# A change to a kernel

A Trainium2 kernel in raw Bass. Each change is traced through the code before it is run; then its result is given, and at the end why.

## The inputs

From the reference program:

~~~python
kernel_name = 'mk_recurrent_d2_jaxref_r8_12aa4e'
~~~

The reference program's inputs, by name, type and shape:

~~~text
L0_attn_x: float32 [1, 2048, 128]
L0_attn_Wq: float32 [128, 128]
L0_attn_bq: float32 [128]
L0_attn_Wk: float32 [128, 32]
L0_attn_bk: float32 [32]
L0_attn_Wv: float32 [128, 32]
L0_attn_bv: float32 [32]
L0_attn_ln_g: float32 [128]
L0_attn_ln_b: float32 [128]
L0_attn_Wo: float32 [128, 128]
L0_attn_bo: float32 [128]
L0_ffn_gate_W: float32 [128, 8]
L0_ffn_W1: float32 [8, 128, 64]
L0_ffn_b1: float32 [8, 64]
L0_ffn_W2: float32 [8, 64, 128]
L0_ffn_b2: float32 [8, 128]
L0_ffn_Ws1: float32 [128, 64]
L0_ffn_bs1: float32 [64]
L0_ffn_Ws2: float32 [64, 128]
L0_ffn_bs2: float32 [128]
L0_ffn_route_scale: float32 []
L1_attn_Wq: float32 [128, 128]
L1_attn_bq: float32 [128]
L1_attn_Wk: float32 [128, 128]
L1_attn_bk: float32 [128]
L1_attn_Wv: float32 [128, 128]
L1_attn_bv: float32 [128]
L1_attn_Wo: float32 [128, 128]
L1_attn_bo: float32 [128]
L1_ffn_router_w: float32 [64, 128]
L1_ffn_w_gate: float32 [64, 128, 96]
L1_ffn_w_up: float32 [64, 128, 96]
L1_ffn_w_down: float32 [64, 96, 128]
L1_ffn_ws_gate_up: float32 [128, 192]
L1_ffn_ws_down: float32 [96, 128]
~~~

## The kernel

This version passes the check below. Parts that the changes do not touch are left out, as marked.

~~~python
import numpy as np
import concourse.bass as bass
from concourse import mybir
from contextlib import ExitStack
FP32 = mybir.dt.float32
BF16 = mybir.dt.bfloat16
I32 = mybir.dt.int32
U32 = mybir.dt.uint32
ALU = mybir.AluOpType
ACT = mybir.ActivationFunctionType
AX = mybir.AxisListType
P = 128
T = 2048
D = 128
NT = T // P
CH = 512
NC = T // CH
TPC = CH // P
H = 16
HD = D // H
KV0 = 4
NG = 4
HPG = H // NG
VW = HD + 1
E0, F0 = 8, 64
# ... lines 26 to 31 stand in the diff
NU = H * NC * MP
V2 = VW * VW
LN_EPS = 1e-5
MASKED = -1e30
YAT_TOP = 1.1
YAT_A = 2.1 * 2.1
YAT_B = 2 * 2.1 - YAT_TOP
IN_SHAPES = {
    "x": (T, D), "Wq0": (D, D), "bq0": (1, D), "Wk0": (D, KV0 * HD), "bk0": (1, KV0 * HD),
# ... lines 41 to 47 left out
def two_layers(nc, ins, out, scratch, lin):
    ctx = ExitStack()
    with ctx:
        def sb(name, shape, dt=FP32):
            return ctx.enter_context(nc.sbuf_tensor(name, shape, dt))
        def sem(name):
            return ctx.enter_context(nc.semaphore(name))
        bank = [ctx.enter_context(nc.psum_tensor(f"bank{i}", [P, CH], FP32)) for i in range(4)]
        pair_bank = [ctx.enter_context(nc.psum_tensor(f"pair_bank{i}", [P, 2, CH], FP32)) for i in range(2)]
        X = sb("X", [P, NT, D])
        XN = sb("XN", [P, NT, D])
        XNT = sb("XNT", [P, T])
        QFT = sb("QFT", [P, H // 2, T], BF16)
        KFT = sb("KFT", [P, H // 2, T], BF16)
        Q32 = sb("Q32", [P, NT, D])
        K32 = sb("K32", [P, NT, D])
        VA = sb("VA", [P, NT, H * VW + 32 - VW])
        WORK = sb("WORK", [P, 2, HPG * 2 * CH])
        SG = sb("SG", [P, NT, D])
        AO = Q32
        ident = sb("ident", [P, P])
# ... lines 69 to 75 stand in the diff
        st = sb("st", [P, NT, 6])
        mv = sb("mv", [P, NT, 2])
        nrm = sb("nrm", [P, 4, NT * H * 2])
        OT = nrm[:, 0:2, :]
# ... lines 80 to 94 left out
        wsgu, wsd = sb("wsgu", [D, 2 * F1]), sb("wsd", [F1, D])
        wgu0 = sb("wgu0", [D, 2 * 2 * JB * F1])
        G32 = sb("G32", [P, H * VW])
        GC = sb("GC", [1, H * VW])
        work = WORK[:, :, :].rearrange("p a b -> p (a b)")
# ... lines 100 to 113 left out
        xn = XN[:].rearrange("p t n -> p (t n)")
        split_rest = [XN[:, 0:2 * TPC, :], XNT[:, 0:2 * CH].rearrange("p (t n) -> p t n", n=D)]
        PW = work[:, 0:NPW * UB * CH].rearrange("p (b u n) -> p b u n", b=NPW, u=UB)
        NUM = work[:, NPW * UB * CH:].rearrange("p (t h n) -> p t h n", t=NT, h=H)
        DEN = nrm[:, 3, 0:NT * H].rearrange("p (t h) -> p t h", h=H)
        TS = nrm[0:V2, 0:2, :]
        a0, a1, a2 = np.cumsum([0, 2 * CH, 2 * TPC * V2]).tolist()
        UCOPY = XNT[:, a0:a1].rearrange("p (b n) -> p b n", b=2)
        TT = XNT[:, a1:a2].rearrange("p (b n) -> p b n", b=2)
        MM = xn[:, 0:2 * MP * V2].rearrange("p (b m n) -> p b m n", b=2, m=MP)
        MT = xn[:, 2 * MP * V2:3 * MP * V2].rearrange("p (m n) -> p m n", m=MP)
        LROW = iota[:, 0:H * V2].rearrange("p (h n) -> p h n", h=H)
        LG, RP, MK, EX = (work[:, (4 + i) * NT * E1:(5 + i) * NT * E1].rearrange("p (t e) -> p t e", t=NT) for i in range(4))
        MX8 = sb("MX8", [P, NT, 8])
        SC = work[0:E1, 0:T]
        IOD = work[0:E1, T:2 * T]
        TK = sb("TK", [E1, CAP])
# ... lines 131 to 146 stand in the diff
        def sems(*names):
            return {n: sem(n) for n in names}
        S = sems(
# ... lines 150 to 158 stand in the diff
                "staged", "dup_staged", "featT_psum", "qfeat_evac", "kfeat_evac",
                "scores", "probs", "sums", "sums_evac", "sumsT", "ao_ready", "lnT_psum", "lnT_ready",
                "y_psum", "y_used", "x_done")}
            for i in range(2)]
        F = sems("gates_psum", "sig_ready", "gates_ready", "gateT_psum", "gateT_ready", "h_psum", "h_act",
# ... lines 164 to 170 stand in the diff
                 "matrices", "combined")
        x_rows = ins["x"].rearrange("(t p) d -> p t d", p=P)
        out_rows = out.rearrange("(t p) d -> p t d", p=P)
        scratch_rows = scratch.rearrange("(t p) n -> p t n", p=P)
        wg_v = ins["w_gate"].rearrange("d (h j f) -> d h j f", h=2, j=NJ)
        wu_v = ins["w_up"].rearrange("d (h j f) -> d h j f", h=2, j=NJ)
        wd_v = ins["w_down"].rearrange("f (h j d) -> f h j d", h=2, j=NJ)
        NJB = NJ // JB
        WEIGHTS = [
            (wqkv0[:, 0:D], ins["Wq0"]), (wqkv0[:, D:D + 32], ins["Wk0"]), (wqkv0[:, D + 32:D + 64], ins["Wv0"]),
            (bqkv0[:, 0:D], ins["bq0"]), (bqkv0[:, D:D + 32], ins["bk0"]), (bqkv0[:, D + 32:D + 64], ins["bv0"]),
            (gate_w[:], ins["gate_W"]), (rscale[:], ins["route_scale"].to_broadcast([P, 1])),
# ... lines 183 to 196 left out
        def yat_units(c):
            return [[(2 * m, 0, CH), (2 * m + 1, CH, CH)] for m in range(NT // 2)]
        UNITS = [causal_units, yat_units]
        KSTEPS = [[(n, k) for n, (c, g) in enumerate(STEPS) for k in range(len(UNITS[l](c)))] for l in range(2)]
# ... lines 201 to 206 left out
        PIECES = (("logits", 0), ("logits", 1), ("values", 0), ("values", 1), ("logits", 2), ("values", 2),
                  ("logits", 3), ("values", 3))
        NPC = len(PIECES)
# ... lines 210 to 216 stand in the diff
        block = ctx.enter_context(nc.Block())
        @block.sync
        def _(sp):
            for c in range(NC):
                sp.dma_start(X[:, c * TPC:(c + 1) * TPC, :], x_rows[:, c * TPC:(c + 1) * TPC, :]).then_inc(x_in[c], 16)
            for dst, src in WEIGHTS:
                sp.dma_start(dst, src).then_inc(S["weights_in"], 16)
            sp.wait_ge(L[1]["xn_ready"], NC)
            sp.dma_start(scratch_rows[:, :, 0:D], XN[:, :, :]).then_inc(S["moe_rows_out"], 16)
            sp.wait_ge(R["route_ready"], 1)
            sp.dma_start(scratch_rows[:, :, D:D + E1], EX).then_inc(S["moe_rows_out"], 16)
            for b in range(NJB):
                if b >= len(wgu):
                    sp.wait_ge(R["gu_psum"], b - len(wgu) + 1)
                for h in range(2):
                    sp.dma_start(wgu[b % len(wgu)][:, 0, h], wg_v[:, h, b * JB:(b + 1) * JB, :]).then_inc(gu_in[b % len(wgu)], 16)
                    sp.dma_start(wgu[b % len(wgu)][:, 1, h], wu_v[:, h, b * JB:(b + 1) * JB, :]).then_inc(gu_in[b % len(wgu)], 16)
                if b >= len(wdn):
                    sp.wait_ge(R["y_psum"], b - len(wdn) + 1)
                for h in range(2):
                    sp.dma_start(wdn[b % len(wdn)][:, h], wd_v[:, h, b * JB:(b + 1) * JB, :]).then_inc(dn_in[b % len(wdn)], 16)
            sp.wait_ge(N1["g_ready"], 1)
            for h in range(H):
                sp.dma_start(lin[h:h + 1, 0:HD * VW].rearrange("a (i j) -> (a i) j", j=VW),
                             G32[h * HD:(h + 1) * HD, h * VW:(h + 1) * VW]).then_inc(S["linear_out"], 16)
            sp.dma_start(lin[:, HD * VW:V2].rearrange("h (a j) -> a h j", a=1), GC[:].rearrange("p (h j) -> p h j", j=VW)).then_inc(S["linear_out"], 16)
            sp.wait_ge(S["linear_out"], 16 * (H + 1))
            sp.wait_ge(R["onehot"], NT)
            sp.dma_start(LROW, lin.rearrange("(a h) n -> a h n", a=1).to_broadcast([P, H, V2])).then_inc(S["linear_in"], 16)
            for c in range(NC):
                sp.wait_ge(L[1]["x_done"], c + 1)
                sp.dma_start(out_rows[:, c * TPC:(c + 1) * TPC, :], X[:, c * TPC:(c + 1) * TPC, :]).then_inc(S["out_stored"], 16)
            sp.wait_ge(S["out_stored"], 16 * NC)
        @block.gpsimd
        def _(pool):
            n_pool = [0]
            def step(ins_):
                n_pool[0] += 1
                ins_.then_inc(S["pool_step"], 1)
                pool.wait_ge(S["pool_step"], n_pool[0])
            pool.memset(ident[:], 0.0)
# ... lines 258 to 261 left out
            pool.memset(ones_col[:], 1.0)
            pool.memset(gsel[:], 0.0)
            pool.memset(gateT, 0.0)
# ... lines 265 to 271 stand in the diff
                                   pattern=[[-1, P]], channel_multiplier=1)
            pool.affine_select(out=mask_qk[:], in_=mask_qk[:], compare_op=ALU.is_ge, fill=MASKED, base=0,
# ... lines 274 to 290 stand in the diff
                if l == 0:
                    for b in range(2):
                        last = pool.memset(KF[:, b, :, 0:nk * 64].rearrange("p t (h n) -> p t h n", n=64)[:, :, :, 0:2], 1.0)
                else:
# ... lines 295 to 297 left out
                    for _ in range(3):
                        bits = np.frombuffer(np.float32(rest).tobytes(), np.uint32)[0]
                        part = np.frombuffer(np.uint32(bits & 0xFFFF0000).tobytes(), np.float32)[0]
                        parts.append(float(part))
# ... lines 302 to 305 left out
            def duplicates(l):
                nk = H if l else KV0
                for c in range(NC):
                    pool.wait_ge(L[l]["staged"], c + 1)
                    q = QF[:, c % 2].rearrange("p t (h n) -> p (t h) n", n=64)
                    if l == 0:
                        pool.tensor_copy(q[:, :, 16:24], q[:, :, 8:16])
                        pool.tensor_copy(q[:, :, 32:40], q[:, :, 8:16])
                    pool.tensor_copy(q[:, :, 48:56], q[:, :, 24:32])
                    k = KF[:, c % 2, :, 0:nk * 64].rearrange("p t (h n) -> p t h n", n=64)
                    pool.tensor_copy(k[:, :, :, 24:32], k[:, :, :, 8:16])
                    pool.tensor_copy(k[:, :, :, 40:48], k[:, :, :, 8:16])
                    pool.tensor_copy(k[:, :, :, 48:56], k[:, :, :, 16:24]).then_inc(L[l]["dup_staged"], 1)
            init_stage(0)
            duplicates(0)
# ... lines 321 to 333 stand in the diff
            def pair_matrices(h):
                if h >= 1:
                    pool.wait_ge(Y["matrices"], h)
                if h >= 2:
                    pool.wait_ge(Y["sums"], NC * MP * (h - 1))
                V3 = VA[:, :, h * VW:(h + 1) * VW].rearrange("p (m b) j -> p m b j", b=2)
                K3 = K32[:, :, h * HD:(h + 1) * HD].rearrange("p (m b) i -> p m b i", b=2)
                m_ = MM[:, h % 2].rearrange("p m (i j) -> p m i j", j=VW)
                t_ = MT.rearrange("p m (i j) -> p m i j", j=VW)
                for b, dst in ((0, m_), (1, t_)):
                    pool.tensor_tensor(dst[:, :, 0:HD, :], V3[:, :, b, :].unsqueeze(2).to_broadcast([P, MP, HD, VW]),
                                       K3[:, :, 1 - b, :].unsqueeze(3).to_broadcast([P, MP, HD, VW]), ALU.mult)
                    last = pool.tensor_scalar(dst[:, :, HD, :], V3[:, :, b, :], YAT_TOP, None, ALU.mult)
                step(last)
                pool.tensor_tensor(MM[:, h % 2], MM[:, h % 2], MT, ALU.add).then_inc(Y["matrices"], 1)
            def combine(i):
# ... lines 350 to 362 left out
                pool.tensor_tensor(DEN[:, ts, h], t_[:, :, 0, HD], t_[:, :, HD, HD], ALU.add).then_inc(Y["combined"], 1)
# ... lines 364 to 370 left out
        def _(act):
            def norm(l):
                act.wait_ge(L[l]["var_ready"], 1)
                act.activation(nrm[:, 1, 0:NT], nrm[:, 0, 0:NT], ACT.Sqrt).then_inc(L[l]["std_ready"], 1)
                for c in range(NC):
                    act.wait_ge(L[l]["xnT_psum"], c + 1)
                    act.copy(XNT[:, c * CH:(c + 1) * CH], bank[c % 2][:]).then_inc(L[l]["xnT_ready"], 1)
            def evacuate_qkv(l, scale, nk, tiles, src_of, done):
                for t in tiles:
                    src = src_of(t)
# ... lines 381 to 383 left out
                    act.copy(VA[:, t, 0:nk * VW].rearrange("p (h n) -> p h n", n=VW)[:, :, 0:HD],
                             src[:, D + nk * HD:D + 2 * nk * HD].rearrange("p (h n) -> p h n", n=HD)).then_inc(L[l][done], 1)
            def evacuate_features(l, c):
                for t in range(c * TPC, (c + 1) * TPC):
                    act.wait_ge(L[l]["featT_psum"], t + 1)
                    src = pair_bank[t % 2][:, 0, :].bitcast(BF16).rearrange("p (a n) -> p a n", n=P)
                    act.copy(QFT[:, :, t * P:(t + 1) * P], src).then_inc(L[l]["qfeat_evac"], 1)
            def duplicates(c):
                act.wait_ge(L[1]["staged"], c + 1)
                q = QF[:, c % 2].rearrange("p t (h n) -> p (t h) n", n=64)
                act.copy(q[:, :, 16:24], q[:, :, 8:16])
                act.copy(q[:, :, 32:40], q[:, :, 8:16]).then_inc(N1["dup_queries"], 1)
# ... lines 396 to 401 left out
            for c in range(NC):
                act.wait_ge(F["gateT_psum"], c + 1)
                act.copy(gateT[0:E0, c * CH:(c + 1) * CH], bank[c % 2][0:E0, :]).then_inc(F["gateT_ready"], 1)
            def ffn_out(c):
                i = down_step(c)
                act.wait_ge(F["h_psum"], i + 1)
                act.copy(SG[:, c * TPC:(c + 1) * TPC, :], bank[i % 2][:].rearrange("p (t n) -> p t n", n=D)).then_inc(F["h_act"], 1)
# ... lines 409 to 419 left out
            def m_rows(n):
                c, g = STEPS[n]
                act.wait_ge(M["mT_psum"], n + 1)
                src = bank[3][:, :].bitcast(BF16).rearrange("p (a n) -> p a n", n=CH)
                act.copy(QFT[0:2, 2 * g:2 * g + 2, c * CH:(c + 1) * CH], src[0:2]).then_inc(M["m_rows_a"], 1)
# ... lines 425 to 438 left out
            def end_layer(l):
                for c in range(NC):
# ... lines 441 to 444 left out
                    else:
                        act.copy(XNT[:, c * CH:(c + 1) * CH], bank[c % 2][:]).then_inc(L[l]["lnT_ready"], 1)
            act.wait_ge(L[0]["ao_ready"], len(STEPS))
            act.activation(SG[:], SG[:], ACT.Silu).then_inc(F["ffn_silu"], 1)
            act.wait_ge(L[0]["ao_ready"], len(STEPS) + 1)
            act.activation(nrm[:, 1, 0:NT], nrm[:, 0, 0:NT], ACT.Sqrt).then_inc(L[0]["std_ready"], 1)
            end_layer(0)
            norm(1)
            for b in range(2):
                act.wait_ge(R["logits_psum"], b + 1)
                act.copy(LG[:, 8 * b:8 * b + 8, :], bank[b][:].rearrange("p (t e) -> p t e", e=E1)).then_inc(R["logits_evac"], 1)
            pair_side = lambda t: pair_bank[t % 2][:, 0, :]
            evacuate_qkv(1, 1.0, H, range(0, 8), pair_side, "even_evac")
# ... lines 458 to 473 stand in the diff
                    act.wait_ge(R["sh_ready"], NC)
# ... lines 475 to 484 stand in the diff
                act.activation(SG[:, t, :], bank[t % 2][:, 0:D], ACT.Silu).then_inc(R["z_silu"], 1)
            for c in range(NC):
                evacuate_features(1, c)
                if c + 2 < NC:
                    duplicates(c + 2)
            act.preload_act_table_set("natural_log_exp_and_others")
            def evacuate_pair_sums(i):
# ... lines 492 to 494 left out
                act.copy(TS[:, i % 2, :], bank[i % 2][0:V2, :]).then_inc(Y["sums_evac"], 1)
            def evacuate_transposed(i):
# ... lines 497 to 499 left out
                act.copy(TT[:, i % 2, :], bank[2 + i % 2][:, 0:TPC * V2]).then_inc(Y["sumsT_evac"], 1)
# ... lines 501 to 518 left out
        def _(dve):
            n_dve = [0]
            def step(ins_):
                n_dve[0] += 1
                ins_.then_inc(S["dve_step"], 1)
                dve.wait_ge(S["dve_step"], n_dve[0])
# ... lines 525 to 528 left out
            def refine(n, add):
                v, s, r, y = (nrm[:, i, 0:n] for i in range(4))
                step(dve.tensor_scalar(s, s, 1e-30, None, ALU.max))
                step(dve.reciprocal(r, s))
                step(dve.tensor_tensor(y, v, r, ALU.mult))
                step(dve.tensor_tensor(y, y, s, ALU.add))
                step(dve.tensor_scalar(y, y, 0.5, add, ALU.mult, ALU.add))
                step(dve.reciprocal(y, y))
# ... lines 537 to 543 left out
            def layernorm(l, src, dst, var_sem, std_wait, done_sem):
                step(dve.tensor_scalar(nrm[:, 0, 0:NT], mv[:, :, 1], LN_EPS, None, ALU.add))
                dve.sem_inc(var_sem, 1)
# ... lines 547 to 553 left out
            def evacuate_odd(l, scale, nk):
                for t in range(1, NT, 2):
                    src = bank[1]
# ... lines 557 to 559 left out
                    dve.tensor_copy(VA[:, t, 0:nk * VW].rearrange("p (h n) -> p h n", n=VW)[:, :, 0:HD],
                                    src[:, D + nk * HD:D + 2 * nk * HD].rearrange("p (h n) -> p h n", n=HD)).then_inc(L[l]["odd_evac"], 1)
# ... lines 562 to 581 left out
            def evacuate_kfeatures(l, nk, c):
                for t in range(c * TPC, (c + 1) * TPC):
                    dve.wait_ge(L[l]["featT_psum"], t + 1)
                    src = pair_bank[t % 2][:, 1, :].bitcast(BF16)[:, 0:nk * 64].rearrange("p (a n) -> p a n", n=P)
                    if l == 0:
                        dve.tensor_copy(KFT[0:64, 0:nk:2, t * P:(t + 1) * P], src[0:64])
                        dve.tensor_copy(KFT[64:128, 1:nk:2, t * P:(t + 1) * P], src[64:128]).then_inc(L[l]["kfeat_evac"], 1)
                    else:
                        dve.tensor_copy(KFT[:, 0:nk // 2, t * P:(t + 1) * P], src).then_inc(L[l]["kfeat_evac"], 1)
# ... lines 591 to 594 left out
            dve.wait_ge(S["consts"], 1)
            evacuate_odd(0, float(HD) ** -0.5, KV0)
            dve.wait_ge(F["sig_ready"], 1)
            dve.wait_ge(S["weights_in"], ALL_WEIGHTS)
# ... lines 599 to 610 left out
            dve.tensor_tensor(gatew[:], small[:, :, 16:24],
                              nrm[:, 1, 0:NT].unsqueeze(2).to_broadcast([P, NT, E0]), ALU.mult).then_inc(F["gates_ready"], 1)
            for c in range(NC):
                for m in range(NM - 1):
# ... lines 615 to 617 left out
                    dve.tensor_tensor(HT(c, m), HT(c, m), bank[2 + i % 2][:], ALU.mult).then_inc(F["h_gated"], 1)
# ... lines 619 to 622 left out
            def maxima(n, lo, hi):
                for i in range(lo, hi):
# ... lines 625 to 629 left out
                    dve.reduce_max(MX[:, n % 2, hd * TPC + qt, kc:kc + 1], bank[u % 2][:, 0:w], AX.X).then_inc(M["max_done"], 1)
            def minus_max(n):
# ... lines 632 to 643 left out
                src = bank[3][:, :].bitcast(BF16).rearrange("p (a n) -> p a n", n=CH)
                dve.tensor_copy(QFT[64:66, 2 * g:2 * g + 2, c * CH:(c + 1) * CH], src[64:66]).then_inc(M["m_rows_b"], 1)
# ... lines 646 to 650 left out
            def normalize(l, n):
                c, g = STEPS[n]
                dve.wait_ge(L[l]["sumsT"], n + 1)
                src = bank[3][:].rearrange("p (t h n) -> p t h n", t=TPC, n=32)
# ... lines 655 to 661 left out
                dve.tensor_tensor(dst, src[:, :, :, 0:HD], den.unsqueeze(3).to_broadcast([P, TPC, HPG, HD]),
                                  ALU.mult).then_inc(L[l]["ao_ready"], 1)
# ... lines 664 to 678 left out
            def add_branches(l, stride):
                for t in range(NT):
                    dve.wait_ge(L[l]["y_psum"], t + 1)
                    dve.tensor_tensor(AO[:, t, :], bank[2 + t % 2][:, 0:D], SG[:, t, :], ALU.mult).then_inc(L[l]["y_used"], 1)
                    dve.wait_ge(L[l]["y_used"], t + 1)
                    last = dve.tensor_tensor(X[:, t, :], X[:, t, :], AO[:, t, :], ALU.add)
# ... lines 685 to 689 left out
            layernorm(0, AO, AO, L[0]["ao_ready"], 2, L[0]["ao_ready"])
            dve.wait_ge(F["ffn_silu"], 1)
            add_branches(0, 0)
            dve.wait_ge(L[0]["x_done"], NC)
# ... lines 694 to 699 stand in the diff
            step(last)
            for t in range(NT):
                last = dve.match_replace(RP[:, t, :], MX8[:, t, :], LG[:, t, :], -3e38)
            step(last)
            dve.tensor_tensor(EX, LG, MX8[:, :, 0:1].to_broadcast([P, NT, E1]), ALU.subtract).then_inc(R["shifted"], 1)
            step(dve.tensor_tensor(MK, LG, RP, ALU.not_equal))
            dve.wait_ge(R["exp_ready"], 1)
            step(dve.tensor_tensor(EX, EX, MK, ALU.mult))
            step(dve.tensor_reduce(nrm[:, 0, 0:NT], EX, axis=AX.X, op=ALU.add))
            step(dve.reciprocal(nrm[:, 1, 0:NT], nrm[:, 0, 0:NT]))
            dve.tensor_tensor(EX, EX, nrm[:, 1, 0:NT].unsqueeze(2).to_broadcast([P, NT, E1]), ALU.mult).then_inc(R["route_ready"], 1)
            dve.wait_ge(S["iota_ready"], 1)
            step(dve.tensor_scalar(IOD, iota[0:E1, :], -1.0, float(T), ALU.mult, ALU.add))
            for c in range(NC):
                dve.wait_ge(R["maskT_psum"], c + 1)
# ... lines 715 to 756 stand in the diff
                    dve.wait_ge(R["y_psum"], b - 1)
# ... lines 758 to 764 stand in the diff
                step(dve.tensor_tensor(y, y, YS[:, 0, jb, :], ALU.subtract))
# ... lines 766 to 771 stand in the diff
                if t >= 2:
                    dve.wait_ge(R["z_psum"], t - 1)
                dve.tensor_tensor(OH[:, t % 2], TOK[:].unsqueeze(2).to_broadcast([P, NJ, P]),
                                   iota[:, t * P:(t + 1) * P].unsqueeze(1).to_broadcast([P, NJ, P]),
                                   ALU.is_equal).then_inc(R["onehot"], 1)
            dve.wait_ge(R["z_psum"], NT)
            for c in range(NC):
                evacuate_kfeatures(1, H, c)
                if c + 2 < NC:
                    split_features(1, H, c + 2)
            for u in range(NU):
# ... lines 783 to 785 left out
                dve.tensor_copy(UCOPY[:, u % 2, :], pair_bank[u % 2][:, 1, :]).then_inc(Y["copied"], 1)
                dve.wait_ge(Y["copied"], u + 1)
                dve.tensor_tensor(PW[:, (u // UB) % NPW, u % UB, :], pair_bank[u % 2][:, 0, :], UCOPY[:, u % 2, :],
                                  ALU.mult).then_inc(Y["product"], 1)
# ... lines 790 to 792 left out
            dve.tensor_tensor(AO[:].rearrange("p t (h n) -> p t h n", n=HD), NUM,
                              DEN.unsqueeze(3).to_broadcast([P, NT, H, HD]), ALU.mult).then_inc(L[1]["ao_ready"], 1)
            add_branches(1, 0)
        @block.tensor
        def _(pe):
# ... lines 798 to 801 left out
            def norm(l):
                for c in range(NC):
# ... lines 804 to 806 left out
                    transpose_tiles(XN, c, bank[c % 2]).then_inc(L[l]["xnT_psum"], 1)
            def project(l, w, b, n):
                pe.wait_ge(L[l]["xnT_ready"], NC)
                for t in range(NT):
                    if t >= 2 and l == 0:
                        pe.wait_ge(L[0]["even_evac" if t % 2 == 0 else "odd_evac"], t // 2)
                    elif t >= 2:
                        pe.wait_ge(L[1]["even_evac"], t - 1)
# ... lines 815 to 817 left out
            def features(l, nk, chunk):
                for t in range(chunk * TPC, (chunk + 1) * TPC):
                    pe.wait_ge(L[l]["dup_staged"], t // TPC + 2)
                    if l == 1:
                        pe.wait_ge(N1["dup_queries"], t // TPC + 1)
# ... lines 823 to 833 left out
            pe.wait_ge(S["consts"], 1)
            norm(0)
            pe.wait_ge(S["weights_in"], ALL_WEIGHTS)
# ... lines 837 to 840 left out
            pe.wait_ge(L[0]["even_evac"], NT // 2)
# ... lines 842 to 850 left out
            def hidden(c):
                for m in range(NM):
# ... lines 853 to 857 left out
                    pe.matmul(bank[i % 2][0:rows, :], w, XNT[:, c * CH:(c + 1) * CH], start=True, stop=True).then_inc(F["h_psum"], 1)
                    if m < NM - 1:
# ... lines 860 to 862 left out
                        pe.matmul(bank[2 + j % 2][:], gsel[:, m, :], gateT[:, c * CH:(c + 1) * CH], start=True, stop=True).then_inc(F["gsel_psum"], 1)
            def down(c):
# ... lines 865 to 868 left out
                for i in range(TPC):
                    t = c * TPC + i
                    o = bank[s_ % 2][:, i * D:(i + 1) * D]
                    cols = slice(i * P, (i + 1) * P)
# ... lines 873 to 1004 left out
            for t in range(NT):
                last = pe.matmul(bank[t // 8][:, (t % 8) * E1:(t % 8 + 1) * E1], XNT[:, t * P:(t + 1) * P], router[:], start=True, stop=True)
# ... lines 1007 to 1011 left out
            for c in range(NC):
                if c >= 2:
                    pe.wait_ge(R["score_ready"], c - 1)
# ... lines 1015 to 1040 stand in the diff
                for which in range(2):
                    for i in range(JB):
# ... lines 1043 to 1049 stand in the diff
                pe.wait_ge(dn_in[b % len(wdn)], 32 * (b // len(wdn) + 1))
                if b >= 2:
                    pe.wait_ge(R["y_split"], b - 1)
                for i in range(JB):
                    for half in range(2):
                        last = pe.matmul(bank[2 + b % 2][64 * half:64 * half + 64, i * D:(i + 1) * D],
# ... lines 1056 to 1077 stand in the diff
                    pe.wait_ge(R["z_silu"], t - 1)
                o = bank[t % 2][:, 0:D]
                pe.matmul(o, SHH[:, t * P:(t + 1) * P], wsd[:], start=True, stop=False)
                for j in range(NJ):
                    for part in range(3):
                        last = pe.matmul(o, OH[:, t % 2, j, :], YS[:, part, j, :], start=False, stop=j == NJ - 1 and part == 2)
                last.then_inc(R["z_psum"], 1)
            pe.wait_ge(R["z_silu"], NT)
            for c in range(NC):
                features(1, H, c)
# ... lines 1088 to 1129 left out
def kernel(**inputs):
# ... lines 1131 to 1162 left out
    scratch = nc.dram_tensor("token_rows", (T, D + E1), FP32, kind="Internal").ap()
    lin = nc.dram_tensor("linear_part", (H, V2), FP32, kind="Internal").ap()
# ... lines 1165 to 1167 left out
~~~

## The check

Each version is built for the chip and then run in the instruction-level simulator with its race detector on. The run must end, and the outputs must be finite and agree with the reference within bounds. A version can fail by a data race, a semaphore race, a deadlock, NaN or inf, wrong values, a read of memory that it has not written, or a refusal by the build. The simulator fills memory that was never written with NaN and refuses most reads of bytes that still belong to an earlier tile.

## Change 1, to the kernel above

~~~diff
--- before.py
+++ after.py
@@ -26,6 +26,9 @@
 E1, F1, TOPK, CAP = 64, 96, 8, 64
 NJ = E1 // 2
 JB = 4
+ROUNDS = CAP // 8
+EPT = P // 8
+QPR = E1 // EPT
 MP = NT // 2
 UB = 4
 NPW = 3
@@ -69,7 +72,10 @@
         identb = sb("identb", [P, P], BF16)
         mask_qk = sb("mask_qk", [P, P], BF16)
         mask_kq = sb("mask_kq", [P, P], BF16)
-        block_mask = sb("block_mask", [P, H, 1])
+        expert_row = sb("expert_row", [E1, EPT, 8])
+        expert_tile = sb("expert_tile", [E1, QPR])
+        row_expert = sb("row_expert", [P, EPT])
+        row_slot = sb("row_slot", [P, 8])
         ones = sb("ones", [1, CH])
         ones_col = sb("ones_col", [P, 1])
         iota = sb("iota", [P, T])
@@ -131,16 +137,21 @@
         TOK = sb("TOK", [P, NJ])
         IDX = sb("IDX", [P, NJ], I32)
         WS = sb("WS", [P, NJ])
+        WT = sb("WT", [E1, CAP])
+        AR = sb("AR", [E1, 2, EPT, 8])
+        WSEL = work[:, NJ * (D + E1):NJ * (D + E1) + ROUNDS * E1].rearrange("p (r q a) -> p r q a", r=ROUNDS, q=QPR)
+        YW = XNT[:, 2 * CH:3 * CH].rearrange("p (j n) -> p j n", n=D)
+        SQ = XNT[:, 3 * CH:4 * CH]
         GX = work[:, 0:NJ * (D + E1)].rearrange("p (j n) -> p j n", j=NJ)
         XBT = KFT[:, :, :].rearrange("p a b -> p (a b)").bitcast(FP32)[:, 0:NJ * P].rearrange("p (j n) -> p j n", j=NJ)
         YS = QFT[:, :, :].rearrange("p a b -> p (a b)")[:, 0:NJ * 3 * D].rearrange("p (k j n) -> p k j n", k=3, j=NJ)
         HH = XN[:].rearrange("p t n -> p (t n)")[0:F1, :].rearrange("p (b n) -> p b n", b=4)
-        SHH = nrm[:].rearrange("p a n -> p (a n)")[0:F1, :]
+        SHH = SG[:].rearrange("p t n -> p (t n)")[0:F1, :]
         later_oh = KFT[:, :, :].rearrange("p a b -> p (a b)").bitcast(FP32)[:, NJ * P:2 * NJ * P]
         later_qft = QFT[:, :, :].rearrange("p a b -> p (a b)").bitcast(FP32)[:, NJ * 3 * D // 2:]
         NGU, NDN = 2 * 2 * JB * F1, 2 * JB * D
         wgu = [m.rearrange("p (w h j f) -> p w h j f", w=2, h=2, j=JB) for m in (
-            wgu0[:], SG[:, JB:NT, :].rearrange("p t n -> p (t n)"), later_oh[:, 0:NGU], later_oh[:, NGU:2 * NGU])]
+            wgu0[:], later_oh[:, 0:NGU], later_oh[:, NGU:2 * NGU])]
         wdn = [m[0:F1].rearrange("p (h j n) -> p h j n", h=2, j=JB) for m in (
             later_qft[:, 0:NDN], later_qft[:, NDN:2 * NDN], later_oh[:, 2 * NGU:2 * NGU + NDN])]
         OH = KFT[:, :, :].rearrange("p a b -> p (a b)")[:, NJ * P * 2:NJ * P * 4].rearrange("p (b j n) -> p b j n", b=2, j=NJ)
@@ -150,9 +161,9 @@
             "x_in", "weights_in", "consts", "iota_ready", "dve_step", "pool_step", "out_stored",
             "moe_rows_out", "linear_out", "linear_in")
         x_in = [sem(f"x_in{c}") for c in range(NC)]
-        gu_in = [sem(f"gate_up_in{c}") for c in range(4)]
+        gu_in = [sem(f"gate_up_in{c}") for c in range(3)]
         dn_in = [sem(f"down_in{c}") for c in range(3)]
-        gath = [sem(f"gath{c}") for c in range(4)]
+        gathered = [sem(f"gathered{c}") for c in range(ROUNDS)]
         L = [
             {n: sem(f"l{i}_{n}") for n in (
                 "var_ready", "std_ready", "xn_ready", "xnT_psum", "xnT_ready", "proj_psum", "even_evac", "odd_evac",
@@ -164,7 +175,7 @@
                  "gsel_psum", "h_gated", "ffn_silu")
         M = sems("max_scores", "max_done", "minus_max", "mT_psum", "m_rows_a", "m_rows_b")
         R = sems("logits_psum", "logits_evac", "shifted", "exp_ready", "route_ready", "maskT_psum", "score_ready",
-                 "slots_ready", "slotT_psum", "idx_ready", "xbT_psum", "xbT_ready", "gu_psum", "silu_ready",
+                 "slots_ready", "slotT_psum", "idx_ready", "tok_psum", "wsel_ready", "wT_psum", "wT_ready", "ws_psum", "ws_ready", "xbT_psum", "xbT_ready", "gu_psum", "silu_ready",
                  "h_ready", "y_psum", "y_split", "onehot", "sh_psum", "sh_silu", "sh_ready", "z_psum", "z_silu")
         N1 = sems("dup_queries", "qk_sq", "qk_norm", "qk_scaled", "g_psum", "g_ready")
         Y = sems("distances", "copied", "product", "logs", "inverse", "sums", "sums_evac", "sumsT", "sumsT_evac",
@@ -210,7 +221,8 @@
         def maxima_after(n, piece):
             total, pieces = len(MAXIMA[n + 1]), NPC * (len(UNITS[0](STEPS[n][0])) - 1) + 2
             return min(total, (piece + 1) * total // pieces)
-        SPLIT_AFTER = (2, 5)
+        SPLIT_AFTER = (3, 5)
+        SQUARES_AFTER, SCALE_AFTER, LINEAR_AFTER = 0, 2, 4
         hidden_step = lambda c, m: NM * c + m + max(0, c - 1)
         down_step = lambda c: NM * min(c + 2, NC) + c
         H_STEPS = down_step(NC - 1) + 1
@@ -265,7 +277,10 @@
             pool.memset(gates[:], -1e30)
             pool.memset(MF[:], 0.0)
             pool.memset(KFT[:, 0:KV0, :].rearrange("p a n -> p (a n)").bitcast(FP32), 0.0)
-            pool.memset(block_mask[:], -1.0)
+            for m in (expert_row, row_slot):
+                pool.memset(m[:], 0.0)
+            for m in (expert_tile, row_expert):
+                pool.memset(m[:], 1.0)
             step(pool.memset(VA[:], 1.0))
             for m in (ident, identb):
                 pool.affine_select(out=m[:], in_=m[:], compare_op=ALU.not_equal, fill=1.0, base=0,
@@ -274,17 +289,31 @@
                                pattern=[[-1, P]], channel_multiplier=1)
             pool.affine_select(out=mask_kq[:], in_=mask_kq[:], compare_op=ALU.is_ge, fill=MASKED, base=0,
                                pattern=[[1, P]], channel_multiplier=-1)
-            step(pool.affine_select(out=block_mask[:, :, 0], in_=block_mask[:, :, 0], compare_op=ALU.is_ge, fill=0.0,
-                                    base=0, pattern=[[-HD, H]], channel_multiplier=1))
-            pool.affine_select(out=block_mask[:, :, 0], in_=block_mask[:, :, 0], compare_op=ALU.is_ge, fill=0.0,
-                               base=HD - 1, pattern=[[HD, H]], channel_multiplier=-1)
+            for q in range(QPR):
+                if q:
+                    step(last)
+                last = pool.affine_select(out=expert_row[:], in_=expert_row[:], compare_op=ALU.not_equal, fill=1.0, base=-EPT * q,
+                                          pattern=[[-1, EPT], [0, 8]], channel_multiplier=1)
+            pool.affine_select(out=expert_tile[:], in_=expert_tile[:], compare_op=ALU.is_ge, fill=0.0, base=0,
+                               pattern=[[-EPT, QPR]], channel_multiplier=1)
+            step(pool.affine_select(out=row_expert[:], in_=row_expert[:], compare_op=ALU.is_ge, fill=0.0, base=0,
+                                    pattern=[[-8, EPT]], channel_multiplier=1))
+            pool.affine_select(out=expert_tile[:], in_=expert_tile[:], compare_op=ALU.is_ge, fill=0.0, base=EPT - 1,
+                               pattern=[[EPT, QPR]], channel_multiplier=-1)
+            pool.affine_select(out=row_expert[:], in_=row_expert[:], compare_op=ALU.is_ge, fill=0.0, base=7,
+                               pattern=[[8, EPT]], channel_multiplier=-1)
+            for a in range(EPT):
+                if a:
+                    step(last)
+                last = pool.affine_select(out=row_slot[:], in_=row_slot[:], compare_op=ALU.not_equal, fill=1.0, base=-8 * a,
+                                          pattern=[[-1, 8]], channel_multiplier=1)
             gs = gsel[0:E0].rearrange("e m (h r) -> e (m h) r", h=2)
             pool.affine_select(out=gs, in_=gs, compare_op=ALU.not_equal, fill=1.0, base=0,
                                pattern=[[-1, E0], [0, F0]], channel_multiplier=1).then_inc(S["consts"], 1)
             def init_stage(l):
                 if l == 1:
                     pool.wait_ge(R["xbT_psum"], NJB)
-                    pool.wait_ge(R["sh_ready"], 1)
+                    pool.wait_ge(R["ws_ready"], 1)
                 step(pool.memset(work, 0.0))
                 qv = QF.rearrange("p b t (h n) -> p (b t h) n", n=64)
                 nk = H if l else KV0
@@ -321,13 +350,14 @@
             pool.wait_ge(F["h_act"], H_STEPS)
             pool.iota(iota[:], pattern=[[1, T]], base=0, channel_multiplier=0,
                       allow_small_or_imprecise_dtypes=True).then_inc(S["iota_ready"], 1)
-            pool.wait_ge(R["idx_ready"], 1)
             pool.wait_ge(S["moe_rows_out"], 32)
-            for j in range(NJ):
-                pool.indirect_dma_start(
-                    out=GX[:, j, :], out_offset=None, in_=scratch[:, :],
-                    in_offset=bass.IndirectOffsetOnAxis(ap=IDX[:, j:j + 1].bitcast(U32), axis=0),
-                ).then_inc(gath[j // (NJ // 4)], 16)
+            for r in range(ROUNDS):
+                pool.wait_ge(R["idx_ready"], r + 1)
+                for j in range(r * QPR, (r + 1) * QPR):
+                    pool.indirect_dma_start(
+                        out=GX[:, j, :], out_offset=None, in_=scratch[:, :],
+                        in_offset=bass.IndirectOffsetOnAxis(ap=IDX[:, j:j + 1].bitcast(U32), axis=0),
+                    ).then_inc(gathered[r], 16)
             init_stage(1)
             duplicates(1)
             pool.wait_ge(S["linear_in"], 16)
@@ -458,16 +488,19 @@
             act.wait_ge(R["shifted"], 1)
             act.activation(EX, EX, ACT.Exp).then_inc(R["exp_ready"], 1)
             evacuate_qkv(1, 1.0, H, range(8, NT), pair_side, "even_evac")
-            act.wait_ge(N1["qk_sq"], 1)
-            act.activation(nrm[:, 1, :], nrm[:, 0, :], ACT.Sqrt).then_inc(N1["qk_norm"], 1)
-            for b in range(NJB):
-                act.wait_ge(R["xbT_psum"], b + 1)
-                act.copy(XBT[:, b * JB:(b + 1) * JB, :].rearrange("p j n -> p (j n)"), bank[b % 2][:]).then_inc(R["xbT_ready"], 1)
-            for c in range(NC):
+            def shared_silu(c):
                 act.wait_ge(R["sh_psum"], c + 1)
                 if c >= 2:
                     act.wait_ge(R["sh_ready"], c - 1)
                 act.activation(HH[:, c % 2, :], pair_bank[c % 2][0:F1, 0, :], ACT.Silu).then_inc(R["sh_silu"], 1)
+            act.wait_ge(S["moe_rows_out"], 32)
+            shared_silu(0)
+            shared_silu(1)
+            for b in range(NJB):
+                act.wait_ge(R["xbT_psum"], b + 1)
+                act.copy(XBT[:, b * JB:(b + 1) * JB, :].rearrange("p j n -> p (j n)"), bank[2 + b % 2][:]).then_inc(R["xbT_ready"], 1)
+            shared_silu(2)
+            shared_silu(3)
             for b in range(NJB):
                 act.wait_ge(R["gu_psum"], b + 1)
                 if b < 2:
@@ -475,10 +508,11 @@
                 else:
                     act.wait_ge(R["h_ready"], b - 1)
                 act.activation(HH[:, b % 2, :], pair_bank[b % 2][0:F1, 0, :], ACT.Silu).then_inc(R["silu_ready"], 1)
-                if b in SPLIT_AFTER:
-                    c = SPLIT_AFTER.index(b) - 1
-                    if c >= 0:
-                        duplicates(c)
+                if b == SQUARES_AFTER + 1:
+                    act.wait_ge(N1["qk_sq"], 1)
+                    act.activation(nrm[:, 1, :], nrm[:, 0, :], ACT.Sqrt).then_inc(N1["qk_norm"], 1)
+                if b == SPLIT_AFTER[0] + 2:
+                    duplicates(0)
             duplicates(1)
             for t in range(NT):
                 act.wait_ge(R["z_psum"], t + 1)
@@ -694,6 +728,24 @@
             for c in range(NC):
                 stats(X, 1, c)
             layernorm(1, X, XN, L[1]["var_ready"], 1, L[1]["xn_ready"])
+            n1 = NT * H
+            flat = [a[:].rearrange("p t n -> p (t n)") for a in (Q32, K32)]
+            def squares():
+                dve.wait_ge(L[1]["even_evac"], NT)
+                for i, src in enumerate(flat):
+                    for c in range(NC):
+                        at = i * n1 + c * TPC * H
+                        step(dve.tensor_tensor(SQ, src[:, c * CH:(c + 1) * CH], src[:, c * CH:(c + 1) * CH], ALU.mult))
+                        step(dve.tensor_reduce(nrm[:, 0, at:at + TPC * H], SQ.rearrange("p (a n) -> p a n", n=HD), axis=AX.X, op=ALU.add))
+                dve.sem_inc(N1["qk_sq"], 1)
+            def scale_queries_keys():
+                dve.wait_ge(N1["qk_norm"], 1)
+                refine(2 * n1, 1e-8)
+                for i, (src, sign) in enumerate(zip(flat, (1.0, -1.0))):
+                    s3 = src.rearrange("p (a n) -> p a n", n=HD)
+                    dve.scalar_tensor_tensor(s3, s3, sign, nrm[:, 3, i * n1:(i + 1) * n1].unsqueeze(2).to_broadcast([P, n1, HD]),
+                                             ALU.mult, ALU.mult).then_inc(N1["qk_scaled"], 1)
+                dve.wait_ge(N1["qk_scaled"], 2)
             dve.wait_ge(R["logits_evac"], 2)
             for t in range(NT):
                 last = dve.max(MX8[:, t, :], LG[:, t, :])
@@ -715,42 +767,37 @@
                 last = dve.tensor_tensor(SC[:, c * CH:(c + 1) * CH], bank[c % 2][0:E1, :], IOD[:, c * CH:(c + 1) * CH], ALU.mult)
                 last.then_inc(R["score_ready"], 1)
             dve.wait_ge(R["score_ready"], NC)
-            for r in range(CAP // 8):
+            def round_indices(r):
+                dve.wait_ge(R["slotT_psum"], r + 1)
+                cols = slice(r * QPR, (r + 1) * QPR)
+                step(dve.tensor_scalar(TOK[:, cols], bank[r % 2][:, 0:QPR], -1.0, float(T), ALU.mult, ALU.add))
+                dve.tensor_scalar(IDX[:, cols], TOK[:, cols], float(T - 1), None, ALU.min).then_inc(R["idx_ready"], 1)
+            for r in range(ROUNDS):
                 step(dve.max(TK[:, 8 * r:8 * r + 8], SC))
-                if r < CAP // 8 - 1:
+                dve.tensor_tensor(AR[:, r % 2], TK[:, 8 * r:8 * r + 8].unsqueeze(1).to_broadcast([E1, EPT, 8]), expert_row[:],
+                                  ALU.mult).then_inc(R["slots_ready"], 1)
+                if r < ROUNDS - 1:
                     step(dve.match_replace(SC, TK[:, 8 * r:8 * r + 8], SC, 0.0))
-            dve.sem_inc(R["slots_ready"], 1)
-            dve.wait_ge(R["slotT_psum"], 1)
-            step(dve.tensor_scalar(TOK[:], bank[0][:, 0:NJ], -1.0, float(T), ALU.mult, ALU.add))
-            dve.tensor_scalar(IDX[:], TOK[:], float(T - 1), None, ALU.min).then_inc(R["idx_ready"], 1)
-            dve.wait_ge(L[1]["even_evac"], NT)
-            dve.wait_ge(S["moe_rows_out"], 32)
-            qflat, kflat = (a[:].rearrange("p t n -> p (t n)") for a in (Q32, K32))
-            n1 = NT * H
-            for i, src in enumerate((qflat, kflat)):
-                tmp = XN[:].rearrange("p t n -> p (t n)")
-                step(dve.tensor_tensor(tmp, src, src, ALU.mult))
-                step(dve.tensor_reduce(nrm[:, 0, i * n1:(i + 1) * n1], tmp.rearrange("p (a n) -> p a n", n=HD), axis=AX.X, op=ALU.add))
-            dve.sem_inc(N1["qk_sq"], 1)
-            dve.wait_ge(N1["qk_norm"], 1)
-            refine(2 * n1, 1e-8)
-            for i, (src, sign) in enumerate(((qflat, 1.0), (kflat, -1.0))):
-                s3 = src.rearrange("p (a n) -> p a n", n=HD)
-                dve.scalar_tensor_tensor(s3, s3, sign, nrm[:, 3, i * n1:(i + 1) * n1].unsqueeze(2).to_broadcast([P, n1, HD]),
-                                         ALU.mult, ALU.mult).then_inc(N1["qk_scaled"], 1)
-            dve.wait_ge(N1["qk_scaled"], 2)
-            dve.wait_ge(N1["g_psum"], 1)
-            dve.tensor_copy(G32[:], bank[2][:, 0:H * VW])
-            dve.tensor_scalar(GC[:], bank[3][0:1, 0:H * VW], -YAT_B, None, ALU.mult).then_inc(N1["g_ready"], 1)
-            for q in range(4):
-                dve.wait_ge(gath[q], 16 * NJ // 4)
-            gx = GX.rearrange("p j n -> p (j n)")
-            dve.tensor_copy(WS[0:64, :], gx[0:64, D:NJ * (D + E1):D + E1 + 1])
-            step(dve.tensor_copy(WS[64:128, :], gx[64:128, D + NJ:NJ * (D + E1):D + E1 + 1]))
+                if r >= 1:
+                    round_indices(r - 1)
+            round_indices(ROUNDS - 1)
             for c in range(NC):
                 dve.wait_ge(R["sh_silu"], c + 1)
                 dve.tensor_tensor(SHH[:, c * CH:(c + 1) * CH], pair_bank[c % 2][0:F1, 1, :],
                                   HH[:, c % 2, :], ALU.mult).then_inc(R["sh_ready"], 1)
+            dve.wait_ge(R["tok_psum"], 1)
+            dve.tensor_scalar(TOK[:], bank[0][:, 0:NJ], -1.0, float(T), ALU.mult, ALU.add)
+            for r in range(ROUNDS):
+                dve.wait_ge(gathered[r], 16 * QPR)
+            for q in range(QPR):
+                last = dve.tensor_tensor(WSEL[:, :, q], GX[:, q:NJ:QPR, D + q * EPT:D + (q + 1) * EPT],
+                                         row_expert[:].unsqueeze(1).to_broadcast([P, ROUNDS, EPT]), ALU.mult)
+            last.then_inc(R["wsel_ready"], 1)
+            dve.wait_ge(R["wT_psum"], 1)
+            dve.tensor_copy(WT[:], bank[1][0:E1, 0:CAP]).then_inc(R["wT_ready"], 1)
+            dve.wait_ge(R["ws_psum"], 1)
+            step(dve.tensor_copy(WS[:], bank[1][:, CAP:CAP + NJ]))
+            dve.sem_inc(R["ws_ready"], 1)
             for b in range(NJB):
                 dve.wait_ge(R["silu_ready"], b + 1)
                 if b >= 2:
@@ -758,7 +805,7 @@
                 dve.tensor_tensor(HH[:, 2 + b % 2, :], pair_bank[b % 2][0:F1, 1, :], HH[:, b % 2, :], ALU.mult).then_inc(R["h_ready"], 1)
                 dve.wait_ge(R["y_psum"], b + 1)
                 jb = slice(b * JB, (b + 1) * JB)
-                y = SG[:, 0:JB, :]
+                y = YW
                 step(dve.tensor_tensor(y, bank[2 + b % 2][:].rearrange("p (j n) -> p j n", n=D),
                                        WS[:, jb].unsqueeze(2).to_broadcast([P, JB, D]), ALU.mult))
                 step(dve.tensor_copy(YS[:, 0, jb, :], y))
@@ -766,6 +813,14 @@
                 step(dve.tensor_copy(YS[:, 1, jb, :], y))
                 step(dve.tensor_tensor(YS[:, 2, jb, :], y, YS[:, 1, jb, :], ALU.subtract))
                 dve.sem_inc(R["y_split"], 1)
+                if b == SQUARES_AFTER:
+                    squares()
+                if b == SCALE_AFTER:
+                    scale_queries_keys()
+                if b == LINEAR_AFTER:
+                    dve.wait_ge(N1["g_psum"], 1)
+                    dve.tensor_copy(G32[:], bank[0][:, 0:H * VW])
+                    dve.tensor_scalar(GC[:], bank[1][0:1, 0:H * VW], -YAT_B, None, ALU.mult).then_inc(N1["g_ready"], 1)
                 if b in SPLIT_AFTER:
                     split_features(1, H, SPLIT_AFTER.index(b))
             for t in range(NT):
@@ -1015,26 +1070,58 @@
                 for i in range(TPC):
                     last = pe.transpose(bank[c % 2][0:E1, i * P:(i + 1) * P], MK[:, c * TPC + i, :], ident[:])
                 last.then_inc(R["maskT_psum"], 1)
-            pe.wait_ge(R["slots_ready"], 1)
+            def shared(c):
+                if c < 2:
+                    pe.wait_ge(L[1]["even_evac"], NT)
+                else:
+                    pe.wait_ge(R["sh_ready"], c - 1)
+                for which in range(2):
+                    last = pe.matmul(pair_bank[c % 2][0:F1, which, :], wsgu[:, which * F1:(which + 1) * F1],
+                                     XNT[:, c * CH:(c + 1) * CH], start=True, stop=True)
+                last.then_inc(R["sh_psum"], 1)
+            shared(0)
+            shared(1)
+            pe.wait_ge(R["score_ready"], NC)
+            for r in range(ROUNDS + 2):
+                if r < ROUNDS:
+                    pe.wait_ge(R["slots_ready"], r + 1)
+                    if r >= 2:
+                        pe.wait_ge(R["idx_ready"], r - 1)
+                    pe.matmul(bank[r % 2][:, 0:QPR], AR[:, r % 2].rearrange("p a s -> p (a s)"), expert_tile[:],
+                              start=True, stop=True).then_inc(R["slotT_psum"], 1)
+                b = r - 2
+                if b >= 0:
+                    pe.wait_ge(gathered[b], 16 * QPR)
+                    if b >= 2:
+                        pe.wait_ge(R["xbT_ready"], b - 1)
+                    for i in range(JB):
+                        last = pe.transpose(bank[2 + b % 2][:, i * P:(i + 1) * P], GX[:, b * JB + i, 0:D], ident[:])
+                    last.then_inc(R["xbT_psum"], 1)
+            pe.wait_ge(R["idx_ready"], ROUNDS)
             for half in range(2):
                 last = pe.matmul(bank[0][64 * half:64 * half + 64, 0:NJ], TK[:], ident[0:E1, half * NJ:(half + 1) * NJ], start=True, stop=True)
-            last.then_inc(R["slotT_psum"], 1)
-            pe.wait_ge(N1["qk_scaled"], 2)
-            for t in range(NT):
-                pe.matmul(bank[2][:, 0:H * VW], K32[:, t, :], VA[:, t, 0:H * VW], start=t == 0, stop=t == NT - 1)
-            for t in range(NT):
-                last = pe.matmul(bank[3][0:1, 0:H * VW], ones_col[:], VA[:, t, 0:H * VW], start=t == 0, stop=t == NT - 1)
-            last.then_inc(N1["g_psum"], 1)
-            pe.wait_ge(R["idx_ready"], 1)
-            for b in range(NJB):
-                pe.wait_ge(gath[b * JB // (NJ // 4)], 16 * NJ // 4)
-                if b >= 2:
-                    pe.wait_ge(R["xbT_ready"], b - 1)
-                for i in range(JB):
-                    last = pe.transpose(bank[b % 2][:, i * P:(i + 1) * P], GX[:, b * JB + i, 0:D], ident[:])
-                last.then_inc(R["xbT_psum"], 1)
+            last.then_inc(R["tok_psum"], 1)
+            shared(2)
+            shared(3)
+            pe.wait_ge(R["wsel_ready"], 1)
+            for r in range(ROUNDS):
+                last = pe.matmul(bank[1][0:E1, 8 * r:8 * r + 8], WSEL[:, r].rearrange("p q a -> p (q a)"), row_slot[:], start=True, stop=True)
+            last.then_inc(R["wT_psum"], 1)
+            pe.wait_ge(R["wT_ready"], 1)
+            for half in range(2):
+                last = pe.matmul(bank[1][64 * half:64 * half + 64, CAP:CAP + NJ], WT[:], ident[0:E1, half * NJ:(half + 1) * NJ], start=True, stop=True)
+            last.then_inc(R["ws_psum"], 1)
+            def linear_part():
+                pe.wait_ge(N1["qk_scaled"], 2)
+                for t in range(NT):
+                    pe.matmul(bank[0][:, 0:H * VW], K32[:, t, :], VA[:, t, 0:H * VW], start=t == 0, stop=t == NT - 1)
+                for t in range(NT):
+                    last = pe.matmul(bank[1][0:1, 0:H * VW], ones_col[:], VA[:, t, 0:H * VW], start=t == 0, stop=t == NT - 1)
+                last.then_inc(N1["g_psum"], 1)
+            xbt5 = XBT.rearrange("p (r q) (a s) -> p r q a s", r=ROUNDS, a=EPT)
+            expert_rows = lambda e: xbt5[:, :, e // EPT, e % EPT, :]
             def gate_up(b):
-                pe.wait_ge(R["xbT_ready"], b + 1)
+                pe.wait_ge(R["xbT_ready"], NJB)
                 pe.wait_ge(gu_in[b % len(wgu)], 64 * (b // len(wgu) + 1))
                 if b >= 2:
                     pe.wait_ge(R["h_ready"], b - 1)
@@ -1043,7 +1130,7 @@
                         for half in range(2):
                             last = pe.matmul(pair_bank[b % 2][0:F1, which, i * P + half * CAP:i * P + (half + 1) * CAP],
                                              wgu[b % len(wgu)][:, which, half, i, :],
-                                             XBT[:, b * JB + i, half * CAP:(half + 1) * CAP], start=True, stop=True)
+                                             expert_rows(half * NJ + b * JB + i), start=True, stop=True)
                 last.then_inc(R["gu_psum"], 1)
             def expert_down(b):
                 pe.wait_ge(R["h_ready"], b + 1)
@@ -1056,22 +1143,16 @@
                                          HH[:, 2 + b % 2, i * P + half * CAP:i * P + (half + 1) * CAP],
                                          wdn[b % len(wdn)][:, half, i, :], start=True, stop=True)
                 last.then_inc(R["y_psum"], 1)
-            for c in range(NC):
-                if c >= 2:
-                    pe.wait_ge(R["sh_ready"], c - 1)
-                for which in range(2):
-                    last = pe.matmul(pair_bank[c % 2][0:F1, which, :], wsgu[:, which * F1:(which + 1) * F1],
-                                     XNT[:, c * CH:(c + 1) * CH], start=True, stop=True)
-                last.then_inc(R["sh_psum"], 1)
             pe.wait_ge(R["sh_ready"], NC)
-            pe.wait_ge(N1["g_ready"], 1)
             gate_up(0)
             for b in range(NJB):
                 if b + 1 < NJB:
                     gate_up(b + 1)
                 expert_down(b)
-            pe.wait_ge(R["sh_ready"], NC)
+                if b == SCALE_AFTER + 1:
+                    linear_part()
             pe.wait_ge(R["y_split"], NJB)
+            pe.wait_ge(N1["g_ready"], 1)
             for t in range(NT):
                 pe.wait_ge(R["onehot"], t + 1)
                 if t >= 2:
~~~

### Trace

1. Hunks in order.
 - Constants: ROUNDS = 8, EPT = 16, QPR = 64/16 = 4.
 - Buffers: block_mask goes; expert_row, expert_tile, row_expert, row_slot arrive.
 - WT, AR are new; WSEL lies in work after GX; YW is XNT[:, 1024:1536], SQ is XNT[:, 1536:2048]; SHH moves from nrm to SG; wgu drops from four buffers to three.
 - Semaphores: gu_in 3, gathered 8, and tok_psum, wsel_ready, wT_psum, wT_ready, ws_psum, ws_ready.
 - Pool: mask builds, init_stage(1) waits ws_ready, gathers per round.
 - Act: shared_silu split, xbT copies from bank 2/3, the Sqrt moved after b == 1, duplicates(0) after b == 5.
 - DVE: squares, scale, per-round indices, WSEL, WT, WS, G32 from banks 0/1.
 - PE: shared, rounds, tok, wT, ws, linear_part, strided gate_up.

2. Slot layout. AR[e, a, s] = TK[e, 8r+s] × expert_row[e, a]; expert_row is 1 where e − a − 16q = 0, so a = e mod 16. expert_tile[e, q] is 1 for 16q ≤ e ≤ 16q+15. The matmul gives out[8a+s, q] = TK[16q+a, 8r+s]. Column j = 4r+q, row 8a+s: expert 16q+a, slot 8r+s. In gate_up, xbt5[:, r, q, a, s] picks e//16, e%16, giving [P, 8, 8] in slot order. For e = 32 + 31 = 63: q = 3, a = 15. `half * NJ + b * JB + i` matches the half weights (w_gate is split h=2, j=32). The moving operand has 64 columns, as its output.

3. Is the rearrange "p (r q) (a s) -> p r q a s" sound? XBT is [P, 32, 128]; r=8, q=4, a=16, s=8. The slice has steps 512 and 1, legal as a 3-D operand.

4. Weights. GX[row, j, D + expert] is the row's routing weight; WSEL[:, r, q, a] = GX[:, 4r+q, 128 + 16q + a] × row_expert[row, a], where row_expert is 1 for 8a ≤ row ≤ 8a+7. The matmul sums over rows with row_slot[row, s] (1 where row − s − 8a = 0): out[(q a), s] = weight of expert 16q+a at slot 8r+s. GX[:, q:NJ:QPR, ...] is [P, 8, 16], as the broadcast. WT [64, 64] then goes through the identity halves into [64·half + slot, j], the layout WS had. Correct.

5. Are empty slots safe? TOK = T for a zero score, IDX clamps at 2047, so gathers are in bounds. Its weight may be nonzero, as under the former code, but OH compares TOK = 2048 against iota and finds nothing. TOK is rebuilt later from TK with the transposed half layout: `dve.tensor_scalar(TOK[:], bank[0][:, 0:NJ], ...)`, the same matmul as before. PE waits idx_ready 8 before writing bank 0, closing the clash with round 6's read.

6. AR double buffer. At r, DVE writes AR[:, r%2]; PE's matmul of r−2 must have read it. DVE runs round_indices(r−1) in iteration r after writing AR r. Before AR at r = 2, iteration 1 called round_indices(0), waiting slotT_psum 1: the matmul of 0 is done. At r = 7, iteration 6 waited slotT_psum 6, so matmul 5 is done. Is TK stable? Different columns. match_replace at r reads TK after step. AR's read of TK follows a step. IDX reads TOK after a step. PSUM bank r%2: matmul r waits idx_ready r−1, meaning rounds to r−2 are read; that increment is on the IDX write, after the stepped bank read. Good.

7. First use of bank 0/1 by round 0: `pe.wait_ge(R["score_ready"], NC)` covers the mask transposes' reads of bank c%2. Banks 2/3 at b = 0: evacuate_qkv reads pair_bank for layer 1, by pair_side, so the qkv projections do not use them. Other layer 1 uses of banks 2/3 are add_branches(0), complete by x_done.

8. PE deadlock? Order: mask transposes, shared(0), shared(1), waiting even_evac 16. Act: even_evac 8..15 are after exp, then moe_rows_out 32, which needs route_ready, from DVE, which needs exp_ready. Maskings then. shared_silu(0) waits sh_psum 1. DVE rounds need PE rounds; PE rounds need score_ready and, at b ≥ 2, xbT_ready from Act after shared_silu(0), (1), which need only PE. At PE r = 2, gathered[0] needs Pool after idx_ready 1. At PE r = 3, slotT needs slots_ready 4; DVE at r = 3 waits slotT 3, issued already. PE in iteration r = 2 blocks on gathered[0] after matmul 2; fine. After the rounds: tok, shared(2) waits sh_ready 1: DVE does it after round_indices(7). shared(3) waits sh_ready 2. Act shared_silu(2) follows xbT_ready 8, satisfied. DVE sh loop ends at c = 3, then tok_psum. wsel, wT, ws chain closes. Act's gate_up loop then starts.

9. HH lives in XN; does Act's write collide with the DMA reading XN? `act.wait_ge(S["moe_rows_out"], 32)` closes it, since 32 needs both DMAs. PE also read the layer 1 rows in XN only in norm(1), done. EX lies in work and GX overwrites work after the same wait. WSEL spans work 6144..6656; LG onwards sits at (4+i)·1024, so LG 4096–5119, RP 5120–6143, MK 6144–7167, EX 7168–8191. GX [0:6144] overlays SC, IOD, LG and RP; WSEL overlays MK. The question is whether the gathers now start while SC is still live.

10. Follow it. `SC = work[0:E1, 0:T]` is columns 0..2047 on partitions 0..63, and no hunk moves it. GX[:, j] is columns 192j..192j+191 on all partitions, so round 0 (j = 0..3) is columns 0..767. DVE, r = 0: max over SC, AR, match_replace rewrites SC. r = 1: the same, then round_indices(0) raises idx_ready to 1. r = 2: `dve.max(TK[:, 16:24], SC)` reads all of SC. Pool has `pool.wait_ge(R["idx_ready"], 1)` and then issues gathers into columns 0..767, partitions 0..63 among them. moe_rows_out 32 is already possible, since route_ready precedes the scores. Does anything hold the gather until round 7's max? Pool's gather 0 waits only idx_ready 1 and moe_rows_out 32; DVE's r = 2 to 7 waits only dve_step and slotT_psum. Nothing orders the gather behind them. Before the change, idx_ready came once, after all eight max passes; that wait was what protected SC.

11. Later rounds add to it: round 1 covers columns 768..1535 after idx_ready 2, round 2 columns 1536..2303, while DVE still runs max and match_replace up to r = 7. match_replace writes SC in place, so there are write-write overlaps with the DMA as well as read-write ones. Values could also go wrong (token features read as scores), but the unordered access comes first.

12. The rest, briefly. SHH in SG: the last printed SG readers before it are add_branches(0), closed by x_done. SQ in XNT columns 1536..2047 is written after gate_up began, hence after sh_ready 4, so shared(3) has read it. G32 from banks 0/1: linear_part comes after WS's read, which h_ready orders. Sqrt at Act b = 1 waits qk_sq, raised after DVE b = 0; scale at DVE b = 2 follows it, so no cycle appears. linear_part at PE b = 3 needs qk_scaled from DVE b = 2, also reachable. The body of split_features is left out, so its reuse of XNT is not judged. The new tiles add only about 2 KiB per partition.

13. Forecast. The layout algebra and the semaphore chains hold, but the per-round gathers write GX over SC while the vector engine still has six selection rounds to run on it. The overlap is unordered on every schedule, so the race detector should report a DMA write against the vector access to SC before any wrong value is compared.

Verdict before the run: it fails with a data race (chance of passing: 4 in 100).

### Result

The version failed with a data race.

~~~text
RaceCondition: Single-core race (core 0)
WRITE(WORK) without proper synchronization with prior op READ(WORK) which is DVE instruction #1168, but this WRITE is only synchronized with DVE instructions through #1167. The current op is SDMA packets on SWDGE queue 0 (qPoolDynamic) engines 0,1,2,3,4,5,6,7,8,9,10,11,12,13,14,15 (#0 on engine 0).
Prior Instruction I-5595 : DVE Max out=[dt.float32@TK_set+16:[[64, 64], [1, 8]]] in=[dt.float32@WORK_set:[[8192, 64], [1, 2048]]]  update:S[dve_step]++1
Current Instruction I-334 :  PL DMACopy out=[dt.float32@WORK_set:[[8192, 128], [1, 192]]] in=[dt.float32@token_rows_set:[[192, 2048], [1, 192]], dt.uint32@IDX_set:[[32, 128], [1, 1]], R[Pool_last_index_332]] queue=qPoolDynamic mode=Copy oob_is_err=True cce_op=AluOpType.bypass single_packet=False ant_dge_precooked=False  update:S[gathered0]+=16
~~~

## Trying a fix

Step 10 found this fault. The refused write is the first round's Pool gather into `WORK` columns 0 to 191 on 128 partitions; the prior read is the r = 2 `dve.max`, DVE #1168, output `TK+16`, input `SC` columns 0 to 2047. The gather's waits cover DVE only through #1167.

~~~diff
--- before.py
+++ after.py
@@ -132,5 +132,5 @@
         LG, RP, MK, EX = (work[:, (4 + i) * NT * E1:(5 + i) * NT * E1].rearrange("p (t e) -> p t e", t=NT) for i in range(4))
         MX8 = sb("MX8", [P, NT, 8])
-        SC = work[0:E1, 0:T]
+        SC = SG[:].rearrange("p t n -> p (t n)")[0:E1, :]
         IOD = work[0:E1, T:2 * T]
         TK = sb("TK", [E1, CAP])
~~~

`SC` leaves the gathers' target, so each round may still gather early. `IOD`, `LG` and `RP` stay under `GX`, but their last reads precede the first `idx_ready`. `SG` holds exactly 2048 columns, its layer 0 reads end before `x_done`, and `SHH` is written only after the stepped last max. No tile grows. The remaining risk is a left-out use of `SG`, or a second fault in the moved squares, feature splits or activation waits that the first race hid. Chance of passing: 83 in 100.

The patched version passed the check.

The pass confirms that moving `SC` into `SG` ends the race; the patched version was not run on a chip. It cures the fault and adds no wait, so the per-round gathers keep their overlap with selection. The cost is that `SG` must stay free during selection, which the try left open for left-out lines; the pass found no conflict there.

## Why change 1 failed

Two accesses to the same bytes from different queues need an order when at least one of them is a write, and a wait on a semaphore orders only what is ordered before the increments that it counts. That rule comes from the code and the message. Before the change, one `idx_ready` came after all eight max passes. The Trainium skill's architecture page calls unsynchronised concurrent access to the same memory a real hazard, so on a chip gathered rows could replace scores still being selected (not run).

The trace in hindsight. The forecast was right, and for the right cause. Step 10 decided it, and its account of the old protection also holds.

Step 7 is false: "Other layer 1 uses of banks 2/3 are add_branches(0)". That call is layer 0; in layer 1, `expert_down` writes `bank[2 + b % 2]` and `add_branches(1, 0)` reads banks 2/3, both later than the rounds. Two slips change nothing in the verdict: step 9's WSEL ends at column 6655, not 6656, and step 11 runs match_replace up to r = 7, where `if r < ROUNDS - 1` stops it at r = 6.

The layout and deadlock reasoning of steps 2 to 8 agrees with the patched version, which keeps those lines; that is a simulator result. Steps 7 and 9 lean partly on left-out lines, and step 12 leaves split_features unjudged. No second fault was named, and the run of the patched version showed none.

To carry over. When one late signal is split into per-round signals so that a DMA can start early, check whether the DMA's destination overlaps a buffer that the later rounds still read or rewrite, since the single signal may have been its only protection.
